# A change to a kernel

A Trainium2 kernel in Tile for eight cores. Each change is traced through the code before it is run; then its result is given, and at the end why.

## The inputs

From the reference program:

~~~python
kernel_name = 'mk_seq_preln_d1_jaxref_r8_94be7d'
_drawn_inputs = setup_float32
def setup_float32(seed: int=0):
    np.random.seed(seed)
    _w = jnp.asarray
    def _L0_attn_setup():
        import jax, jax.numpy as jnp
        import numpy as np
        D_MODEL = 128
        NUM_HEADS = 16
        DEPTH = D_MODEL // NUM_HEADS
        def _split_heads(t, B, S):
            return t.reshape(B, S, NUM_HEADS, DEPTH).transpose(0, 2, 1, 3)
        key = jax.random.key(0)
        ks = jax.random.split(key, 5)
        B, S = (2, 256)
        scale = 1.0 / np.sqrt(D_MODEL)
        return {'x': jax.random.normal(ks[0], (B, S, D_MODEL), dtype=jnp.float32), 'wq': jax.random.normal(ks[1], (D_MODEL, D_MODEL), dtype=jnp.float32) * scale, 'wk': jax.random.normal(ks[2], (D_MODEL, D_MODEL), dtype=jnp.float32) * scale, 'wv': jax.random.normal(ks[3], (D_MODEL, D_MODEL), dtype=jnp.float32) * scale, 'wo': jax.random.normal(ks[4], (D_MODEL, D_MODEL), dtype=jnp.float32) * scale, 'bo': jnp.zeros((D_MODEL,), dtype=jnp.float32)}
    _L0_attn_in = _L0_attn_setup()
    def _L0_ffn_setup():
        import jax, jax.numpy as jnp
        import numpy as np
        TOP_K = 2
        def _mlp(x, w_fc, w_proj):
            return jnp.square(jax.nn.relu(x @ w_fc.T)) @ w_proj.T
        key = jax.random.key(0)
        ks = jax.random.split(key, 6)
        B, S, D, E = (4, 256, 128, 8)
        d_ff = 4 * D
        x = jax.random.normal(ks[0], (B, S, D), dtype=jnp.float32)
        router_w = jax.random.normal(ks[1], (E, D), dtype=jnp.float32) * 0.02
        w_fc = jax.random.normal(ks[2], (E, d_ff, D), dtype=jnp.float32) * 0.02
        w_proj = jax.random.normal(ks[3], (E, D, d_ff), dtype=jnp.float32) * 0.02
        shared_fc = jax.random.normal(ks[4], (d_ff, D), dtype=jnp.float32) * 0.02
        shared_proj = jax.random.normal(ks[5], (D, d_ff), dtype=jnp.float32) * 0.02
        return {'x': x, 'router_w': router_w, 'w_fc': w_fc, 'w_proj': w_proj, 'shared_fc': shared_fc, 'shared_proj': shared_proj}
    _L0_ffn_in = _L0_ffn_setup()
    _d = {'L0_attn_x': _L0_attn_in['x'], 'L0_attn_wq': _L0_attn_in['wq'], 'L0_attn_wk': _L0_attn_in['wk'], 'L0_attn_wv': _L0_attn_in['wv'], 'L0_attn_wo': _L0_attn_in['wo'], 'L0_attn_bo': _L0_attn_in['bo'], 'L0_ffn_router_w': _L0_ffn_in['router_w'], 'L0_ffn_w_fc': _L0_ffn_in['w_fc'], 'L0_ffn_w_proj': _L0_ffn_in['w_proj'], 'L0_ffn_shared_fc': _L0_ffn_in['shared_fc'], 'L0_ffn_shared_proj': _L0_ffn_in['shared_proj']}
    _x0 = _d['L0_attn_x']
    _d['L0_attn_x'] = jax.random.normal(jax.random.fold_in(jax.random.key(0), 1), (32, 256, 128), dtype=_x0.dtype)
    del _x0
    return _d
def setup_float32(seed=0):
    import zlib
    import numpy as np
    out = dict(_drawn_inputs(seed))
    spreads = {'L0_attn_bo': (0.0, 0.1)}
    factors = {'L0_ffn_router_w': 3.234, 'L0_ffn_w_fc': 3.116, 'L0_ffn_w_proj': 2.854}
    for name, (base, spread) in spreads.items():
        noise = np.random.default_rng([zlib.crc32(name.encode()), seed]).standard_normal(out[name].shape)
        drawn = base * np.exp(spread * noise) if base else spread * noise
        out[name] = jnp.asarray(drawn.astype(out[name].dtype))
    for name, factor in factors.items():
        out[name] = (out[name] * factor).astype(out[name].dtype)
    return out
def setup_inputs():
    return {k: jnp.asarray(v).astype(jnp.bfloat16) for k, v in setup_float32(0).items()}
~~~

## The kernel

This version passes the check below.

~~~python
from concourse import bass, mybir
from concourse.libnrt import PhysicalAddress, get_dma_mask_from_physical, logical_to_physical_core_id
from concourse.masks import make_identity
BF = mybir.dt.bfloat16
F32 = mybir.dt.float32
ACTF = mybir.ActivationFunctionType
ALU = mybir.AluOpType
AX = mybir.AxisListType
NB = 4
D = 128
E = 8
SCALE = 1.0 / (8.0 ** 0.5)
def input_shard_spec():
    cores = ("core_a", "core_b", "hbm")
    return {
        "L0_attn_x": (cores, None, None),
        "L0_ffn_w_fc": (cores, None, None),
        "L0_ffn_w_proj": (cores, None, None),
    }
def _rank0_sends(tc, cc, dst, src, sem):
    for arm in tc.SwitchCoreId([mybir.EngineType.Pool], n=128):
        me = arm.logical % 8
        base = arm.logical - me
        root = _phys(base)
        if me:
            cc.remote_dma(dst[:, me], src, remote_sem=sem, pid=root.pnc, routing_id=root.rid,
                          dma_engine_mask=_mask(arm.logical, base))
        else:
            total = sum(bin(_mask(base + r, base)).count("1") for r in range(1, 8))
            cc.wait_entry_barrier(synchronizes=[dst[:]])
            cc.wait_inc(sem, total, acquire=[dst[:]])
def _phys(logical):
    return PhysicalAddress.from_phys(logical_to_physical_core_id(logical))
def _mask(src, dst):
    return get_dma_mask_from_physical(logical_to_physical_core_id(src), logical_to_physical_core_id(dst))
def kernel(tc, ins, outs):
    nc = tc.nc
    x, out = ins["L0_attn_x"], outs[0]
    with (
        tc.sbuf_pool(name="const", bufs=1) as cp,
        tc.sbuf_pool(name="work", bufs=2) as wp,
        tc.sbuf_pool(name="hid", bufs=4) as hp,
        tc.psum_pool(name="big", bufs=3) as pb,
        tc.psum_pool(name="acc", bufs=1) as pa,
        tc.tile_pool(name="dram", bufs=2, space=bass.MemoryType.DRAM) as dp,
    ):
        nc.scalar.preload_act_table_set("natural_log_exp_and_others")
        x_sb = cp.tile([128, NB, 2, D], BF, name="x_sb")
        wts = {}
        for n in ("wq", "wk", "wv", "wo"):
            wts[n] = cp.tile([D, D], BF, name=n)
        bo_b = cp.tile([128, D], BF, name="bo_b")
        rw = cp.tile([E, D], BF, name="rw")
        fc_nat = cp.tile([128, 2, 4, D], BF, name="fc_nat")
        pj_nat = cp.tile([128, 2, 512], BF, name="pj_nat")
        def ldw(eng, n):
            eng.dma_start(out=wts[n][:], in_=ins["L0_attn_" + n][:, :])
        nc.sync.dma_start(out=x_sb[:, 0], in_=x[0].rearrange("(p t) d -> p t d", t=2))
        ldw(nc.scalar, "wk")
        ldw(nc.sync, "wq")
        ldw(nc.scalar, "wv")
        ident = cp.tile([128, 128], BF, name="ident")
        make_identity(nc, ident[:])
        for b in range(1, NB):
            nc.sync.dma_start(out=x_sb[:, b], in_=x[b].rearrange("(p t) d -> p t d", t=2))
        nc.scalar.dma_start(out=fc_nat[:, 0], in_=ins["L0_ffn_w_fc"][0].rearrange("(p c) d -> p c d", c=4))
        nc.scalar.dma_start(out=pj_nat[:, 0], in_=ins["L0_ffn_w_proj"][0])
        nc.sync.dma_start(out=bo_b[:], in_=ins["L0_attn_bo"][None, :].to_broadcast([128, D]))
        ldw(nc.sync, "wo")
        nc.sync.dma_start(out=rw[:], in_=ins["L0_ffn_router_w"][:, :])
        nc.sync.dma_start(out=fc_nat[:, 1], in_=ins["L0_ffn_shared_fc"].rearrange("(p c) d -> p c d", c=4))
        nc.sync.dma_start(out=pj_nat[:, 1], in_=ins["L0_ffn_shared_proj"][:, :])
        eps = cp.tile([128, 1], F32, name="eps")
        nc.gpsimd.memset(eps[:], 1e-5)
        wqp = cp.tile([128, 2, 2, 128], BF, name="wqp")
        wkp = cp.tile([128, 2, 128], BF, name="wkp")
        nc.gpsimd.memset(wqp[:], 0.0)
        nc.gpsimd.memset(wkp[:], 0.0)
        wq4 = wts["wq"][:].rearrange("p (T g j d) -> p T g j d", T=2, g=4, j=2)
        wk4 = wts["wk"][:].rearrange("p (T gj d) -> p T gj d", T=2, d=8)
        wqp4 = wqp[:].rearrange("p T j (g jj d) -> p T j g jj d", g=4, jj=2)
        kbi = cp.tile([128, 1], F32, name="kbi")
        def consts():
            for j in range(2):
                nc.vector.tensor_copy(out=wqp4[:, :, j, :, j, 0:8], in_=wq4[:, :, :, j, :])
            nc.vector.tensor_copy(out=wkp[:].rearrange("p T (gj d) -> p T gj d", d=16)[:, :, :, 0:8], in_=wk4)
            nc.vector.reduce_sum(out=kbi[:], in_=ident[:].rearrange("p (a c) -> p a c", c=16)[:, :, 8], axis=AX.X)
        vm = cp.tile([128, NB, 2, 16, 9], BF, name="vm")
        nc.gpsimd.memset(vm[:, :, :, :, 8:9], 1.0)
        xb = cp.tile([128, NB, 2, D], F32, name="xb")
        rwT = cp.tile([D, E], BF, name="rwT")
        xnT = cp.tile([128, NB, 2, 128], BF, name="xnT")
        kT = cp.tile([128, 2, NB * 256], BF, name="kT")
        qT = cp.tile([128, 2, 2, NB * 256], BF, name="qT")
        wmine = cp.tile([128, 2, 1024], BF, name="wmine")
        wall = cp.tile([128, 8, 1024], BF, name="wall")
        def fcT(e, c):
            return (wmine[:, 1] if e == E else wall[:, e])[:, c * 128:(c + 1) * 128]
        def pjT(e, c):
            return (wmine[:, 1] if e == E else wall[:, e])[:, 512 + c * 128:512 + (c + 1) * 128]
        every = [cp.tile([128, 8, 2 * D], BF, name=f"every{b}") for b in range(NB)]
        def layernorm(src, dst, nt, tag):
            st = wp.tile([128, nt, 6], F32, tag=tag + "st", name="st")
            mv = wp.tile([128, nt, 2], F32, tag=tag + "mv", name="mv")
            for t in range(nt):
                nc.vector.bn_stats(out=st[:, t], in_=src[:, t])
                nc.vector.bn_aggr(out=mv[:, t], in_=st[:, t])
            rs = wp.tile([128, nt], F32, tag=tag + "rs", name="rs")
            nc.scalar.activation(out=rs[:], in_=mv[:, :, 1], func=ACTF.Ln, bias=eps[:])
            nc.scalar.activation(out=rs[:], in_=rs[:], func=ACTF.Exp, scale=-0.5)
            for t in range(nt):
                nc.vector.tensor_scalar(out=dst[:, t], in0=src[:, t], scalar1=mv[:, t, 0:1], scalar2=rs[:, t:t + 1],
                                        op0=ALU.subtract, op1=ALU.mult)
        xns = {}
        banks = ["m", "yp"]
        def bank_tile(name):
            banks.append(banks.pop(0))
            return pa.tile([128, 512], F32, tag=banks[-1], name=name)
        def pro_ln(b):
            xns[b] = wp.tile([128, 2, D], BF, tag="xn", name="xn", bufs=4)
            layernorm(x_sb[:, b], xns[b], 2, "l1")
        def pro_t(b0, n):
            pp = bank_tile("pp")
            tpv = pp[:].bitcast(BF)
            for b in range(b0, b0 + n):
                for t in range(2):
                    c = 2 * (b - b0) + t
                    nc.tensor.transpose(tpv[:, c * 128:(c + 1) * 128], xns[b][:, t], ident[:])
            nc.vector.tensor_copy(out=xnT[:, b0:b0 + n].rearrange("p b t n -> p (b t n)"), in_=tpv[:, 0:256 * n])
        def pro_k(b):
            xT = xnT[:, b].rearrange("p t n -> p (t n)")
            kp = bank_tile("kp")[:].rearrange("p (T n) -> p T n", T=2)
            for T in range(2):
                nc.tensor.matmul(kp[:, T], lhsT=wkp[:, T], rhs=xT, start=True, stop=True)
            nc.vector.tensor_scalar(out=kT[:, :, 256 * b:256 * b + 256], in0=kp, scalar1=kbi[:], scalar2=None, op0=ALU.add)
        def pro_q(b):
            xT = xnT[:, b].rearrange("p t n -> p (t n)")
            qp = pb.tile([128, 2, 2, 256], F32, tag="big", name="qp")
            for T in range(2):
                for j in range(2):
                    nc.tensor.matmul(qp[:, T, j], lhsT=wqp[:, T, j], rhs=xT, start=True, stop=True)
                act = nc.vector.tensor_copy if (T and b) else nc.scalar.copy
                act(out=qT[:, T, :, 256 * b:256 * b + 256], in_=qp[:, T])
        def pro_v(b):
            xT = xnT[:, b].rearrange("p t n -> p (t n)")
            vp = bank_tile("vp")
            for t in range(2):
                nc.tensor.matmul(vp[:, t * 128:(t + 1) * 128], lhsT=xT[:, t * 128:(t + 1) * 128], rhs=wts["wv"][:], start=True, stop=True)
            nc.vector.tensor_copy(out=vm[:, b, :, :, 0:8], in_=vp[:, 0:256].rearrange("p (t h d) -> p t h d", t=2, d=8))
        def weights(e):
            pv = pj_nat[:, e].rearrange("p (f c) -> p c f", c=4)
            for half in range(2):
                tpv = bank_tile("tpw")[:].bitcast(BF)
                for c in range(4):
                    nc.tensor.transpose(tpv[:, c * 128:(c + 1) * 128], pv[:, c] if half else fc_nat[:, e, c], ident[:])
                nc.vector.tensor_copy(out=wmine[:, e, half * 512:half * 512 + 512], in_=tpv[:, 0:512])
        def router_w():
            rpv = bank_tile("rps")[:].bitcast(BF)
            nc.tensor.transpose(rpv[:, 0:E], rw[:], ident[0:E, 0:E])
            nc.vector.tensor_copy(out=rwT[:], in_=rpv[:, 0:E])
        P_tiles = {}
        def att_scores(b, i):
            T, kt = i // 2, i % 2
            if i == 0:
                P_tiles[b] = wp.tile([128, 2, 16, 256], BF, tag="P", name="P", bufs=3)
            sps = [pb.tile([128, 2, 2, 256], F32, tag="big", name="sp") for _ in range(2)]
            for gp in range(2):
                for gg in range(2):
                    g = 2 * gp + gg
                    r = slice(32 * g, 32 * g + 32)
                    nc.tensor.matmul(sps[gp][:, gg], lhsT=kT[r, T, b * 256 + kt * 128:b * 256 + kt * 128 + 128],
                                     rhs=qT[r, T, :, b * 256:(b + 1) * 256], start=True, stop=True, tile_position=(32 * g, 0))
            for gp in range(2):
                h0 = 8 * T + 4 * gp
                nc.scalar.activation(out=P_tiles[b][:, kt, h0:h0 + 4].rearrange("p h q -> p (h q)"),
                                     in_=sps[gp][:].rearrange("p g j q -> p (g j q)"), func=ACTF.Exp, scale=SCALE)
        x1s = {}
        def att_out(b):
            P = P_tiles[b]
            bt = "yp" if b == 0 else "m"
            nd = pa.tile([128, 2, 16, 9], F32, tag=bt, name="nd")
            for h in range(16):
                for t in range(2):
                    for kt in range(2):
                        nc.tensor.matmul(nd[:, t, h], lhsT=P[:, kt, h, t * 128:(t + 1) * 128], rhs=vm[:, b, kt, h],
                                         start=(kt == 0), stop=(kt == 1))
            rec = wp.tile([128, 2, 16, 1], F32, tag="rec", name="rec")
            nc.vector.reciprocal(out=rec[:], in_=nd[:, :, :, 8:9])
            ctx = wp.tile([128, 2, 16, 8], BF, tag="ctx", name="ctx")
            nc.vector.tensor_mul(out=ctx[:], in0=nd[:, :, :, 0:8], in1=rec[:].to_broadcast([128, 2, 16, 8]))
            cps = pa.tile([128, 512], F32, tag=bt, name="cps")
            cpv = cps[:].bitcast(BF)
            for t in range(2):
                nc.tensor.transpose(cpv[:, t * 128:(t + 1) * 128], ctx[:, t].rearrange("p h d -> p (h d)"), ident[:])
            cT = wp.tile([128, 256], BF, tag="cT", name="cT")
            nc.vector.tensor_copy(out=cT[:], in_=cpv[:, 0:256])
            op = pa.tile([128, 512], F32, tag=bt, name="op")
            for t in range(2):
                nc.tensor.matmul(op[:, t * 128:(t + 1) * 128], lhsT=cT[:, t * 128:(t + 1) * 128], rhs=wts["wo"][:], start=True, stop=True)
            x1 = wp.tile([128, 2, D], F32, tag="x1", name="x1", bufs=3)
            nc.vector.tensor_add(out=x1[:], in0=op[:, 0:256].rearrange("p (t d) -> p t d", t=2), in1=xb[:, b])
            x1s[b] = x1
        ffn_in = {}
        x2s = {}
        def ffn_prep(b):
            bt = "yp" if b == 0 else "m"
            x1 = x1s[b]
            xn = wp.tile([128, 2, D], BF, tag="xn2", name="xn2")
            layernorm(x1, xn, 2, "l2")
            tp = pa.tile([128, 512], F32, tag=bt, name="tp2")
            tpv = tp[:].bitcast(BF)
            for t in range(2):
                nc.tensor.transpose(tpv[:, t * 128:(t + 1) * 128], xn[:, t], ident[:])
            x2T = wp.tile([128, 2, 128], BF, tag="x2T", name="x2T")
            nc.vector.tensor_copy(out=x2T[:], in_=tpv[:, 0:256].rearrange("p (t n) -> p t n", t=2))
            lp = pa.tile([128, 512], F32, tag=bt, name="lp")
            lg = lp[:, 0:16].rearrange("p (t e) -> p t e", t=2)
            for t in range(2):
                nc.tensor.matmul(lg[:, t], lhsT=x2T[:, t], rhs=rwT[:], start=True, stop=True)
            m8 = wp.tile([128, 2, E], F32, tag="m8", name="m8")
            for t in range(2):
                nc.vector.max(out=m8[:, t], in_=lg[:, t])
            dl = wp.tile([128, 2, E], F32, tag="dl", name="dl")
            nc.vector.tensor_sub(out=dl[:], in0=lg, in1=m8[:, :, 0:1].to_broadcast([128, 2, E]))
            mk = wp.tile([128, 2, E], F32, tag="mk", name="mk")
            nc.vector.tensor_tensor(out=mk[:], in0=lg, in1=m8[:, :, 1:2].to_broadcast([128, 2, E]), op=ALU.is_ge)
            ex = wp.tile([128, 2, 2, E], F32, tag="ex", name="ex")
            nc.scalar.activation(out=ex[:, 0], in_=dl[:], func=ACTF.Exp)
            eh = wp.tile([128, 2, E], F32, tag="eh", name="eh")
            nc.scalar.activation(out=eh[:], in_=dl[:], func=ACTF.Exp, scale=0.5)
            nc.vector.tensor_mul(out=ex[:, 1], in0=mk[:], in1=ex[:, 0])
            zs = wp.tile([128, 2, 2], F32, tag="zs", name="zs")
            nc.vector.reduce_sum(out=zs[:], in_=ex[:], axis=AX.X)
            dn = wp.tile([128, 2], F32, tag="dn", name="dn")
            nc.vector.scalar_tensor_tensor(out=dn[:], in0=zs[:, 0], scalar=1e-9, in1=zs[:, 1], op0=ALU.mult, op1=ALU.max)
            nc.scalar.activation(out=dn[:], in_=dn[:], func=ACTF.Ln)
            nc.scalar.activation(out=dn[:], in_=dn[:], func=ACTF.Exp, scale=-0.5)
            nc.vector.tensor_mul(out=mk[:], in0=eh[:], in1=mk[:])
            sq = wp.tile([128, 2, E], BF, tag="sq", name="sq")
            nc.vector.tensor_mul(out=sq[:], in0=mk[:], in1=dn[:].unsqueeze(2).to_broadcast([128, 2, E]))
            xsT = wp.tile([128, 2, E, 128], BF, tag="xsT", name="xsT")
            if b == 0:
                for t in range(2):
                    bp = pb.tile([128, E, 128], F32, tag="big", name="bp")
                    for e in range(E):
                        nc.tensor.matmul(bp[:, e], lhsT=sq[:, t, e:e + 1].to_broadcast([128, 128]), rhs=ident[:], start=True, stop=True)
                    nc.vector.tensor_mul(out=xsT[:, t], in0=x2T[:, t:t + 1].to_broadcast([128, E, 128]), in1=bp[:])
            else:
                sp = pa.tile([128, 512], F32, tag=bt, name="sqp")
                spv = sp[:].bitcast(BF)
                nc.tensor.transpose(spv[0:16, 0:128], sq[:].rearrange("p t e -> p (t e)"), ident[:])
                sqT = wp.tile([16, 128], BF, tag="sqT", name="sqT")
                nc.vector.tensor_copy(out=sqT[:], in_=spv[0:16, 0:128])
                sqd = dp.tile([16, 128], BF, tag="sqd", name="sqd")
                nc.sync.dma_start(out=sqd[:], in_=sqT[:])
                bc = wp.tile([128, 2, E, 128], BF, tag="bc", name="bc")
                nc.sync.dma_start(out=bc[:].rearrange("p t e n -> p (t e n)"),
                                  in_=sqd[:].rearrange("r n -> (r n)").unsqueeze(0).to_broadcast([128, 2048]))
                for t in range(2):
                    nc.vector.tensor_mul(out=xsT[:, t], in0=x2T[:, t:t + 1].to_broadcast([128, E, 128]), in1=bc[:, t])
            x2s[b] = x2T
            yp = pa.tile([128, 2, D], F32, tag="yp", name="yp")
            ffn_in[b] = (xsT, yp)
        def ffn_expert(b, i, e):
            xsT, yp = ffn_in[b]
            hps = pb.tile([128, 4, 256], F32, tag="big", name="hps")
            for c in range(4):
                nc.tensor.matmul(hps[:, c], lhsT=fcT(e, c), rhs=(x2s[b][:] if e == E else xsT[:, :, e]), start=True, stop=True)
            hr = hp.tile([128, 4, 256], BF, tag="hr", name="hr")
            hs = hp.tile([128, 4, 256], BF, tag="hs", name="hs")
            if i % 3 != 1:
                nc.scalar.activation(out=hr[:], in_=hps[:], func=ACTF.Relu)
            else:
                nc.vector.tensor_scalar_max(out=hr[:], in0=hps[:], scalar1=0.0)
            if i % 3 == 1:
                nc.gpsimd.tensor_mul(out=hs[:], in0=hr[:], in1=hr[:])
            else:
                nc.vector.tensor_mul(out=hs[:], in0=hr[:], in1=hr[:])
            hss[b, i] = hs
        hss = {}
        def ffn_y(b, i, e):
            yp = ffn_in[b][1]
            hs = hss[b, i]
            for c in range(4):
                for t in range(2):
                    nc.tensor.matmul(yp[:, t], lhsT=hs[:, c, t * 128:(t + 1) * 128], rhs=pjT(e, c),
                                     start=(i == 0 and c == 0 and t == 0), stop=(i == E and c == 3),
                                     skip_group_check=True)
        yo = cp.tile([128, NB, 2, D], BF, name="yo")
        def ffn_out(b):
            xsT, yp = ffn_in[b]
            nc.vector.tensor_add(out=yo[:, b], in0=yp[:], in1=x1s[b][:])
        order = [E] + list(range(E))
        def sends(b):
            _rank0_sends(tc, cc, every[b], yo[:, b].rearrange("p t d -> p (t d)"), cc.sems[b])
            nc.vector.tensor_copy(out=every[b][:, 0], in_=yo[:, b].rearrange("p t d -> p (t d)"))
            ov = out[:, :, :].rearrange("(r b) (p t) d -> b p r (t d)", r=8, t=2)
            (nc.sync if b % 2 else nc.scalar).dma_start(out=ov[b], in_=every[b][:])
        warm = cp.tile([128, 512], BF, name="warm")
        nc.vector.memset(warm[:], 0.0)
        wps = pa.tile([128, 512], F32, tag="m", name="wps")
        for _ in range(10):
            nc.tensor.matmul(wps[:], lhsT=warm[:, 0:128], rhs=warm[:], start=True, stop=True)
        def send_weights():
            with tc.collective(replica_groups=[list(range(8))], shared_outs=[wall[:]], sems=1) as cw:
                inc = cw.remote_dma_broadcast_einops(wall[:], wmine[:, 0], remote_sem=cw.sems[0], repeat="R p f -> S p R f")
                cw.wait_inc(cw.sems[0], inc, acquire=[wall[:]])
        def early(b):
            for t in range(2):
                nc.gpsimd.tensor_add(out=xb[:, b, t], in0=x_sb[:, b, t], in1=bo_b[:])
        with tc.manual_schedule(engines={mybir.EngineType.DVE}):
            pro_ln(0)
            consts()
            pro_t(0, 1)
            pro_k(0)
            pro_q(0)
            att_scores(0, 0)
            pro_ln(1)
        early(0)
        weights(0)
        send_weights()
        att_scores(0, 1)
        pro_ln(2)
        pro_ln(3)
        pro_t(1, 3)
        pro_k(1)
        pro_q(1)
        att_scores(0, 2)
        att_scores(0, 3)
        pro_v(0)
        router_w()
        banks.remove("yp")
        att_out(0)
        ffn_prep(0)
        pro_k(2)
        pro_q(2)
        pro_v(1)
        pro_k(3)
        pro_q(3)
        weights(1)
        pro_v(2)
        pro_v(3)
        for b in range(1, NB):
            early(b)
        for b in range(NB):
            nc.gpsimd.memset(every[b][:], 0.0)
        ev = []
        for b in range(NB):
            if b:
                ev.append((4 * (b + 1) - 0.5, "B", b, 0))
            for i in range(4):
                if b:
                    ev.append((4 * b + i, "A", b, i))
            for i in range(9):
                p = 9 + (9 * b + i) / 3
                ev.append((p, "C", b, i))
                ev.append((p + 0.7, "Y", b, i))
            ev.append((p + 0.8, "O", b, 0))
        ev.sort()
        with tc.collective(replica_groups=[list(range(8))], shared_outs=[every[b][:] for b in range(NB)], sems=NB) as cc:
            for _, k, b, i in ev:
                if k == "A":
                    att_scores(b, i)
                elif k == "B":
                    att_out(b)
                    ffn_prep(b)
                elif k == "C":
                    ffn_expert(b, i, order[i])
                elif k == "Y":
                    ffn_y(b, i, order[i])
                elif k == "O":
                    ffn_out(b)
                    sends(b)
~~~

## The check

Each version is built for the chip and then run in the instruction-level simulator with its race detector on. The run must end, and the outputs must be finite and agree with the reference within bounds. A version can fail by a data race, a semaphore race, a deadlock, NaN or inf, wrong values, a read of memory that it has not written, or a refusal by the build. The simulator fills memory that was never written with NaN and refuses most reads of bytes that still belong to an earlier tile. Tile gives a tile its slot at its first write; tiles of one tag take their slots in the order in which the code first writes them, while other ready work may be reordered; a deadlock over slots is found when the kernel is built.

## Change 1, to the kernel above

~~~diff
--- before.py
+++ after.py
@@ -133,14 +133,16 @@
             for T in range(2):
                 nc.tensor.matmul(kp[:, T], lhsT=wkp[:, T], rhs=xT, start=True, stop=True)
             nc.vector.tensor_scalar(out=kT[:, :, 256 * b:256 * b + 256], in0=kp, scalar1=kbi[:], scalar2=None, op0=ALU.add)
-        def pro_q(b):
+        def pro_q(b, one_bank=False):
             xT = xnT[:, b].rearrange("p t n -> p (t n)")
-            qp = pb.tile([128, 2, 2, 256], F32, tag="big", name="qp")
+            if not one_bank:
+                qp = pb.tile([128, 2, 2, 256], F32, tag="big", name="qp")
             for T in range(2):
+                qt = bank_tile("qp1")[:].rearrange("p (j n) -> p j n", j=2) if one_bank else qp[:, T]
                 for j in range(2):
-                    nc.tensor.matmul(qp[:, T, j], lhsT=wqp[:, T, j], rhs=xT, start=True, stop=True)
+                    nc.tensor.matmul(qt[:, j], lhsT=wqp[:, T, j], rhs=xT, start=True, stop=True)
                 act = nc.vector.tensor_copy if (T and b) else nc.scalar.copy
-                act(out=qT[:, T, :, 256 * b:256 * b + 256], in_=qp[:, T])
+                act(out=qT[:, T, :, 256 * b:256 * b + 256], in_=qt)
         def pro_v(b):
             xT = xnT[:, b].rearrange("p t n -> p (t n)")
             vp = bank_tile("vp")
@@ -238,6 +240,12 @@
             nc.vector.tensor_mul(out=mk[:], in0=eh[:], in1=mk[:])
             sq = wp.tile([128, 2, E], BF, tag="sq", name="sq")
             nc.vector.tensor_mul(out=sq[:], in0=mk[:], in1=dn[:].unsqueeze(2).to_broadcast([128, 2, E]))
+            sqs[b] = sq
+            x2s[b] = x2T
+        sqs = {}
+        def ffn_scale(b):
+            bt = "yp" if b == 0 else "m"
+            sq, x2T = sqs[b], x2s[b]
             xsT = wp.tile([128, 2, E, 128], BF, tag="xsT", name="xsT")
             if b == 0:
                 for t in range(2):
@@ -258,7 +266,6 @@
                                   in_=sqd[:].rearrange("r n -> (r n)").unsqueeze(0).to_broadcast([128, 2048]))
                 for t in range(2):
                     nc.vector.tensor_mul(out=xsT[:, t], in0=x2T[:, t:t + 1].to_broadcast([128, E, 128]), in1=bc[:, t])
-            x2s[b] = x2T
             yp = pa.tile([128, 2, D], F32, tag="yp", name="yp")
             ffn_in[b] = (xsT, yp)
         def ffn_expert(b, i, e):
@@ -319,55 +326,66 @@
         early(0)
         weights(0)
         send_weights()
-        att_scores(0, 1)
-        pro_ln(2)
-        pro_ln(3)
-        pro_t(1, 3)
-        pro_k(1)
-        pro_q(1)
-        att_scores(0, 2)
-        att_scores(0, 3)
-        pro_v(0)
-        router_w()
-        banks.remove("yp")
-        att_out(0)
-        ffn_prep(0)
-        pro_k(2)
-        pro_q(2)
-        pro_v(1)
-        pro_k(3)
-        pro_q(3)
-        weights(1)
-        pro_v(2)
-        pro_v(3)
-        for b in range(1, NB):
-            early(b)
         for b in range(NB):
             nc.gpsimd.memset(every[b][:], 0.0)
         ev = []
+        def at(when, fn, *args):
+            ev.append((when, len(ev), fn, args))
+        def expert(b, i):
+            ffn_expert(b, i, order[i])
+        def project(b, i):
+            ffn_y(b, i, order[i])
+        def one_bank_only():
+            banks.remove("yp")
+        def finish(b):
+            ffn_out(b)
+            sends(b)
+        def clear(b):
+            early(b)
+        A0 = 17.0
         for b in range(NB):
-            if b:
-                ev.append((4 * (b + 1) - 0.5, "B", b, 0))
             for i in range(4):
-                if b:
-                    ev.append((4 * b + i, "A", b, i))
+                if b < 3:
+                    at(A0 + 7.4 * b + 1.85 * i, att_scores, b, i) if b or i else None
+                else:
+                    at(40.5 + 2.6 * i, att_scores, b, i)
+        at(17.1, pro_t, 1, 1)
+        at(17.2, pro_k, 1)
+        at(17.3, pro_q, 1, True)
+        at(20.0, pro_v, 0)
+        at(20.1, router_w)
+        at(20.2, pro_ln, 2)
+        at(20.3, pro_ln, 3)
+        at(21.0, pro_t, 2, 2)
+        at(22.0, pro_k, 2)
+        at(24.0, one_bank_only)
+        at(24.1, att_out, 0)
+        at(24.2, pro_q, 2)
+        at(26.0, pro_k, 3)
+        at(28.5, pro_q, 3)
+        at(28.6, pro_v, 1)
+        at(28.7, ffn_prep, 0)
+        at(29.0, weights, 1)
+        at(30.0, pro_v, 2)
+        at(30.1, pro_v, 3)
+        for b in range(1, NB):
+            at(24.3, clear, b)
+        at(32.0, att_out, 1)
+        at(33.0, ffn_prep, 1)
+        at(35.5, ffn_scale, 0)
+        at(36.0, ffn_scale, 1)
+        at(41.0, att_out, 2)
+        at(42.0, ffn_prep, 2)
+        at(49.0, ffn_scale, 2)
+        at(50.5, att_out, 3)
+        at(51.0, ffn_prep, 3)
+        at(55.0, ffn_scale, 3)
+        for b, (t0, dt) in enumerate(((37, 1.35), (49.2, 1.15), (59.6, 1.1), (69.6, 1.1))):
             for i in range(9):
-                p = 9 + (9 * b + i) / 3
-                ev.append((p, "C", b, i))
-                ev.append((p + 0.7, "Y", b, i))
-            ev.append((p + 0.8, "O", b, 0))
-        ev.sort()
+                at(t0 + dt * i, expert, b, i)
+                at(t0 + dt * i + 2.2, project, b, i)
+            at(t0 + dt * 8 + 2.3, finish, b)
+        ev.sort(key=lambda v: v[:2])
         with tc.collective(replica_groups=[list(range(8))], shared_outs=[every[b][:] for b in range(NB)], sems=NB) as cc:
-            for _, k, b, i in ev:
-                if k == "A":
-                    att_scores(b, i)
-                elif k == "B":
-                    att_out(b)
-                    ffn_prep(b)
-                elif k == "C":
-                    ffn_expert(b, i, order[i])
-                elif k == "Y":
-                    ffn_y(b, i, order[i])
-                elif k == "O":
-                    ffn_out(b)
-                    sends(b)
+            for _, _, fn, args in ev:
+                fn(*args)
~~~

### Trace

1. Hunks in order.
 - `pro_q` gains `one_bank`: with it, two `bank_tile("qp1")` tiles (tags m/yp) replace one "big" tile, and the copies read `qt`.
 - `ffn_prep` now ends at `sqs[b] = sq; x2s[b] = x2T`. The rest becomes `ffn_scale`, which writes `xsT` and makes the `yp` tile.
 - The straight-line prologue after `send_weights()` and the old event list become one timed list of `at(...)` entries, sorted and run inside `cc`. The `every` memsets now precede the early adds for b=1..3.

2. New names. `sqs = {}` is bound before any call of `ffn_prep`. `ffn_scale` recomputes `bt` and takes `sq, x2T` from the dictionaries. `xsT` and `yp` are local and stored in `ffn_in[b]`. The sort key `v[:2]` is a time and a unique index, so functions are never compared. The `at(...) if b or i else None` line skips only scores (0,0), which already ran in the manual block.

3. Is `pro_q(1, True)` legal? The tile is [128,512] F32, 2048 bytes, one bank. `"p (j n) -> p j n"` gives [128,2,256], and `qt[:, j]` has 256 columns. Two `start=True` matmuls hit one bank. The Trainium skill's PSUM page says the flag clears bits, not data, and neither matmul is accumulated onto later, so j=0's values survive. The copy's output `qT[:, T, :, 256:512]` is [128,2,256] as well. T=0 goes to ScalarE and T=1 (b=1) to VectorE, from different tiles; both engines may read PSUM. In the default path `qt = qp[:, T]` equals the old operand.

4. Are producers traced before readers?
 - Batch 1: `pro_t(1,1)` 17.1, `pro_k` 17.2, `pro_q` 17.3, scores 24.4 to 29.95, `pro_v(1)` 28.6, `early` 24.3, `att_out(1)` 32.0.
 - Batch 0: scores 18.85, 20.7, 22.55; `pro_v(0)` 20.0; `att_out(0)` 24.1.
 - Batch 2: `pro_ln` 20.2, `pro_t(2,2)` 21.0, `pro_k` 22.0, `pro_q` 24.2, scores 31.8 to 37.35, `pro_v` 30.0, `att_out` 41.0.
 - Batch 3: `pro_ln` 20.3, transposed at 21.0, `pro_k` 26.0, `pro_q` 28.5, scores 40.5 to 48.3, `pro_v` 30.1, `att_out` 50.5.
 - `router_w` 20.1 precedes `ffn_prep(0)` 28.7; `weights(1)` 29.0 precedes expert(0,0) at 37.
 - Scale/expert pairs: 35.5/37, 36/49.2, 49.0/59.6, 55.0/69.6.
 Every read follows its write under the same name. `pro_t(2,2)` uses c=0..3, so 512 bf16 columns, inside the bank.

5. Tag "yp", one slot. `one_bank_only` at 24.0 precedes `att_out(0)`, so later `bank_tile` calls rotate over "m" alone. `att_out(0)` and `ffn_prep(0)` use nd, cps, op, tp2, lp in sequence. The accumulators come next: first writes at 39.2, 51.4, 61.8, 71.8. Last reads, `ffn_out`, at 50.1, 60.7, 70.7, 80.7. Each read precedes the next first write, so no accumulator waits for work behind itself.

6. Accumulation order. `project` follows its expert by 2.2; with dt 1.1, project i ties with expert i+2 up to rounding, and either order is sound. Within a batch, i rises, so `start=(i == 0 and c == 0 and t == 0)` is first into the bank; t=1 then finds clear bits and overwrites. `finish` is 0.1 after project 8.

7. Tag "m", one slot: `pro_k(3)`, `pro_v(1)`, `weights(1)`, `pro_v(2)`, `pro_v(3)`, `att_out(1)`, tp2, lp, sqp(36), `att_out(2)`, prep 2, sqp(49), `att_out(3)`, prep 3, sqp(55). Each tile's last reader is a copy, or a vector operation of the same function, that needs no later "m" tile. Moving sqp away from `ffn_prep` leaves no "m" tile open between, because `sq` is in SBUF.

8. SBUF tags with few slots.
 - `sq` (2): prep 2 at 42 reuses sq0, read at 35.5; prep 3 at 51 reuses sq1, read at 36.
 - `x2T` (2): x2T0 is last read by expert(0,0) at 37, before 42; x2T1 at 49.2, before 51.
 - `x1` (3): x1(3) at 50.5 follows `ffn_out(0)` at 50.1.
 - `P` (3): P3 at 40.5 follows `att_out(0)`.
 - `hs`/`hr` (4): about three products are outstanding.
 - `xsT` (2): xsT2 at 49.0 follows expert(0,8) at 47.8. xsT3 at 55.0 does not follow expert(1,8) at 58.4.

9. Can xsT3 deadlock? Its first write is `nc.vector.tensor_mul(out=xsT[:, t] ...)` in `ffn_scale(3)`, needing xsT1's release. Experts (1,6), (1,7), (1,8) at 56.1, 57.25, 58.4 still read xsT1. If VectorE and TensorE both kept strict code order, project(1,6) at 58.3 would want hs(1,6), whose VectorE product is traced behind the xsT3 product, and expert(1,8) would stand behind project(1,6): a cycle. Among these tiles, only those of one tag are held to code order of first write, though. The hr, hs and hps writes carry other tags and are ready, so they go ahead of the blocked product. Does any of them depend on xsT3? Its readers are experts of batch 3 from 70.7 on. The "big" tag orders hps(1,6..8) ahead of those, and hps slots are released by relus of batch 1. No true cycle remains. `manual_schedule` binds VectorE only inside its closed block. The cost is a late xsT3, not a stall.

10. Tag "big", three slots of two banks. Scores take two, hps one, bp one each. `ffn_scale(0)` at 35.5 may tie with scores (2,2); both are complete units whose readers need only P or xsT0. hps(0,i) interleaves with scores (3,i); release runs through hr, hs and yp(0), which is free after `ffn_prep(0)`. Nothing circles.

11. Collective and GpSimd. The `every` memsets stay before `with tc.collective(...) as cc`. `early(b)` at 24.3 writes `xb`, not a shared output. `sends` runs in batch order on `cc.sems[b]`, one semaphore each, as its unchanged body shows. Rank 0's wait is met by other ranks' sends, which need nothing after it from rank 0. GpSimd gets only SBUF operands. `send_weights` still precedes every read of `wall`.

12. Space: no SBUF tag grows; "qp1" reuses existing banks, so PSUM stays at 6 + 2 banks.

13. Weighing: the sole uneasy point is xsT3, traced ahead of xsT1's last readers; it is closed by the absence of any true dependency from experts (1,6..8) to xsT3, given that ready work may move ahead. The riskiest new access is `qt[:, j]`, closed by the `"p (j n) -> p j n"` line. The forecast is a pass, with a slot deadlock as the main alternative.

Verdict before the run: it passes the check (chance of passing: 80 in 100).

### Result

The version passed the check.

## Why change 1 passed

A near version failed with a data race:

~~~text
concourse.bass_interp.WorkerRaceCondition: Worker process crashed during simulation: 1 (exit code 1)
Worker 1 raised bass_rust.RaceCondition: Multi-core race on every0_156: prior op issued by core 0, current op issued by core 1 (detected on core 0)
WRITE(every0_156) without proper synchronization with prior op WRITE(every0_156) which is core 0 Pool instruction #23, but this WRITE is only synchronized with core 0 Pool instructions through #10.
Prior Instruction I-435 :  PL Memset out=[dt.bfloat16@every0_156_set:[[2048, 128], [1, 2048]]] mode=Const constant=0  update:S[Pool_88]++1 layer=timed_kernel
[cut]
~~~

From that version to this one:

~~~diff
--- before.py
+++ after.py
@@ -327,4 +327,6 @@
         weights(0)
         send_weights()
+        for b in range(NB):
+            nc.gpsimd.memset(every[b][:], 0.0)
         ev = []
         def at(when, fn, *args):
@@ -341,5 +343,4 @@
         def clear(b):
             early(b)
-            nc.gpsimd.memset(every[b][:], 0.0)
         A0 = 17.0
         for b in range(NB):
@@ -370,5 +371,4 @@
         for b in range(1, NB):
             at(24.3, clear, b)
-        at(24.4, nc.gpsimd.memset, every[0][:], 0.0)
         at(32.0, att_out, 1)
         at(33.0, ffn_prep, 1)
~~~

The place most easily broken is the clearing of `every[b]`, because the peers write into rank 0's copy through `cc.remote_dma(dst[:, me], ...)`. The lines that keep it right are `for b in range(NB): nc.gpsimd.memset(every[b][:], 0.0)`, placed before `with tc.collective(... shared_outs=[every[b][:] ...])`.

The near version cleared `every[0]` through `at(24.4, nc.gpsimd.memset, ...)` and the others in `clear`, so these ran inside the collective. Its message names the pair: core 1's write to `every0_156` against core 0's Pool memset #23 (I-435), while that write is synchronized with core 0's Pool only through #10. The memset pattern of 2048 elements per partition is the whole 8 × 256 buffer, so it covers the peers' slots too.

The deciding rule is shown by the message together with the differing lines: here a peer's send is ordered after what the destination core did to the shared buffer before entering the collective, not after a clear issued inside it. That the entry signal sits between #10 and #23 is likely; the code that emits it is not printed. For `every[1]` to `every[3]` the same race is likely, but the message does not name them. The original passing kernel also cleared before its `with`.

The re-timed slots hold too: accumulators are first written at 39.2, 51.4, 61.8 and 71.8, and the earlier ones are read out at 50.1, 60.7 and 70.7.

On a chip. No chip run of this version is shown, and a pass in the simulator leaves that open.

The trace in hindsight. Step 11 carries the case with "The `every` memsets stay before `with tc.collective(...) as cc`". It gives the placement but not its purpose: in the near run the clear inside the collective was unordered with a peer's remote write. The trace ranked the xsT3 slot as the uneasy point instead.

Recounted, step 9 holds: expert(1,8) is at 58.4, `ffn_scale(3)` at 55.0, project(1,6) at 58.3, and the first reader of xsT3 is expert(3,1) at 70.7, since `order[0]` is `E`. Its closing relies on ready work moving ahead, and the pass settles that no slot deadlock was built.

To carry over. When work is moved into a collective's event list, check that every local clear of a buffer in `shared_outs` still comes before the collective is entered, since peers' pushes here were not ordered after a clear issued inside it.
